# A change to a kernel

A Trainium2 kernel in raw Bass. Each change is traced through the code before it is run; then its result is given, and at the end why.

## The inputs

From the reference program:

~~~python
kernel_name = 'mk_metaformer_d1_conv_nchw256_r4_0c400a'
_drawn_inputs = setup_inputs
def setup_inputs(seed: int=0):
    np.random.seed(seed)
    _w = jnp.asarray
    def _rec_inputs():
        import jax
        import jax.numpy as jnp
        _gk = jax.random.key(seed)
        x = -0.0003957 + 1 * jax.random.normal(jax.random.fold_in(_gk, 1), (16, 64, 56, 56), jnp.float32)
        return x
    x = _rec_inputs()
    def _L0_conv_setup():
        import jax, jax.numpy as jnp
        import numpy as np
        B, C, H, W = (16, 64, 56, 56)
        K = 7
        G = 16
        RR = 4
        CR = C // RR
        EPS = 1e-05
        key = jax.random.key(seed)
        ks = jax.random.split(key, 7)
        s1 = 1.0 / np.sqrt(C)
        s2 = 1.0 / np.sqrt(CR)
        return {'x': jax.random.normal(ks[0], (B, C, H, W), jnp.float32), 'w1': jax.random.uniform(ks[1], (CR, C), jnp.float32, -s1, s1), 'b1': jax.random.uniform(ks[2], (CR,), jnp.float32, -s1, s1), 'gamma': jnp.ones((CR,), jnp.float32), 'beta': jnp.zeros((CR,), jnp.float32), 'w2': jax.random.uniform(ks[3], (K * K * G, CR), jnp.float32, -s2, s2), 'b2': jax.random.uniform(ks[4], (K * K * G,), jnp.float32, -s2, s2)}
    _L0_conv_all = _L0_conv_setup()
    _L0_conv_in = {k: v for k, v in _L0_conv_all.items() if k in ('w1', 'b1', 'gamma', 'beta', 'w2', 'b2')}
    del _L0_conv_all
    def _L0_ffn_setup():
        import jax, jax.numpy as jnp
        import numpy as np
        TOP_K = 2
        key = jax.random.key(seed)
        ks = jax.random.split(key, 4)
        B, L, D, H, E = (8, 1024, 64, 256, 8)
        s = 0.02
        return {'x': jax.random.normal(ks[0], (B, L, D), jnp.float32), 'Wg': jax.random.normal(ks[1], (D, E), jnp.float32) * s, 'bg': jnp.zeros((E,), jnp.float32), 'W1': jax.random.normal(ks[2], (E, D, H), jnp.float32) * s, 'b1': jnp.zeros((E, H), jnp.float32), 'W2': jax.random.normal(ks[3], (E, H, D), jnp.float32) * s, 'b2': jnp.zeros((E, D), jnp.float32)}
    _L0_ffn_all = _L0_ffn_setup()
    _L0_ffn_in = {k: v for k, v in _L0_ffn_all.items() if k in ('Wg', 'bg', 'W1', 'b1', 'W2', 'b2')}
    del _L0_ffn_all
    return {'x': x, 'L0_conv_w1': _L0_conv_in['w1'], 'L0_conv_b1': _L0_conv_in['b1'], 'L0_conv_gamma': _L0_conv_in['gamma'], 'L0_conv_beta': _L0_conv_in['beta'], 'L0_conv_w2': _L0_conv_in['w2'], 'L0_conv_b2': _L0_conv_in['b2'], 'L0_ffn_Wg': _L0_ffn_in['Wg'], 'L0_ffn_bg': _L0_ffn_in['bg'], 'L0_ffn_W1': _L0_ffn_in['W1'], 'L0_ffn_b1': _L0_ffn_in['b1'], 'L0_ffn_W2': _L0_ffn_in['W2'], 'L0_ffn_b2': _L0_ffn_in['b2']}
def setup_inputs(seed=0):
    import zlib
    import numpy as np
    out = dict(_drawn_inputs(seed))
    spreads = {'L0_conv_gamma': (1.0, 0.2),
     'L0_conv_beta': (0.0, 0.1),
     'L0_ffn_bg': (0.0, 0.496),
     'L0_ffn_b1': (0.0, 0.8),
     'L0_ffn_b2': (0.0, 0.368)}
    factors = {'L0_conv_b1': 8.0, 'L0_ffn_Wg': 2.804, 'L0_ffn_W1': 8.0, 'L0_ffn_W2': 7.475}
    for name, (base, spread) in spreads.items():
        noise = np.random.default_rng([zlib.crc32(name.encode()), seed]).standard_normal(out[name].shape)
        drawn = base * np.exp(spread * noise) if base else spread * noise
        out[name] = jnp.asarray(drawn.astype(out[name].dtype))
    for name, factor in factors.items():
        out[name] = (out[name] * factor).astype(out[name].dtype)
    return out
~~~

## The kernel

This version passes the check below. Parts that the changes do not touch are left out, as marked.

~~~python
from contextlib import ExitStack
import concourse.bass as bass
from concourse import mybir
F32 = mybir.dt.float32
F32R = mybir.dt.float32r
I32 = mybir.dt.int32
U32 = mybir.dt.uint32
ALU = mybir.AluOpType
ACT = mybir.ActivationFunctionType
AX_X = mybir.AxisListType.X
P = 128
B, C, H, W = 16, 64, 56, 56
# ... lines 13 to 17 left out
CR = 16
F = CR + 1
E = 8
# ... lines 21 to 23 left out
PARITY = 2
# ... lines 25 to 31 left out
TOKENS = B * HW
# ... lines 33 to 37 left out
BB = BATCH * GROUP
DUOS = E * (E - 1) // 2
TILE_BLOCKS = 3
TILE = TILE_BLOCKS * P
TILES = (TOKENS + DUOS * (TILE - 1)) // TILE
TABLE = 2 * P
# ... lines 44 to 49 left out
PACK = 643
PACK_LO, PACK_W2, PACK_B1, PACK_B2 = HID, 2 * HID, 2 * HID + 2 * C, 2 * HID + 2 * C + 2
GATE_COLS = C + E
WP = 64
MROWS = 7
MF = MROWS * F
BLOCKS = H // MROWS
# ... lines 57 to 75 left out
UNITS_OF = [[(i, [(m, q) for m in STRIP_BLOCKS[r]] if len(STRIP_BLOCKS[r]) == 2
              else [(STRIP_BLOCKS[r][0], q), (STRIP_BLOCKS[r][0], q + 1)])
             for i, r in enumerate(strips) for q in range(0, CH, 3 - len(STRIP_BLOCKS[r]))]
            for strips in STRIP_SETS]
NU = len(UNITS_OF[0])
LAST_UNIT = [max(u for u, (i, _) in enumerate(UNITS_OF[0]) if i == k) for k in range(len(STRIP_SETS[0]))]
XS_H = C * P8 * WP
XS_SIZE = PARITY * H * XS_H
# ... lines 84 to 101 left out
class ExpertTables:
    def __init__(self, nc, kept):
        def sb(name, shape, dt=F32):
            return kept.enter_context(nc.sbuf_tensor("moe_" + name, shape, dt))
        self.gate_rhs = sb("gate_rhs", [P, GATE_COLS])
        self.wg_raw = sb("wg_raw", [P, E])
        self.bg_s = sb("bg_s", [P, E])
        self.rank = sb("rank", [P, E])
# ... lines 110 to 116 left out
        self.token_id = sb("token_id", [P, CHUNKS, GROUP], I32)
        self.steps = sb("steps", [P, E - 2])
        self.tile_no = sb("tile_no", [P, 2])
        self.blank = sb("blank", [P, TILE_BLOCKS, ROW])
def metaformer_block(nc, x, conv_w1, conv_b1, gamma, beta, conv_w2, conv_b2,
                     wg, bg, w1, b1, w2, b2, out):
    xs = nc.dram_tensor("xs", (XS_SIZE + WP,), F32)
    rs = nc.dram_tensor("rs", (H, PARITY, CR, P8, W), F32)
    ones = nc.dram_tensor("ones_rows", (MROWS, BLOCKS * PARITY * P8 * W), F32)
# ... lines 126 to 131 stand in the diff
    with ExitStack() as kept:
        ident = kept.enter_context(nc.sbuf_tensor("ident", [P, P], F32))
        affine = kept.enter_context(nc.sbuf_tensor("affine", [MF, 2], F32))
        pick = kept.enter_context(nc.sbuf_tensor("pick", [MF, PICK0 + 32], F32))
# ... lines 136 to 144 stand in the diff
    STEPS = P8 * UNITS
    PER = 2 * UNITS
    PAIR_ROWS = H // UNITS
    GROUPS = 4
    with ExitStack() as ctx:
        def sb(name, shape, dt=F32):
            return ctx.enter_context(nc.sbuf_tensor(name, shape, dt))
        def ps(name, shape):
            return ctx.enter_context(nc.psum_tensor(name, shape, F32))
        def sem(name):
            return ctx.enter_context(nc.semaphore(name))
# ... lines 156 to 169 left out
        b2_s = sb("b2_s", [P, E])
        whole = sb("whole", [P, DUOS], I32)
        ones = sb("ones", [MROWS * BLOCKS * PARITY, P8 * W])
# ... lines 173 to 229 left out
        tab = tables
        block = ctx.enter_context(nc.Block())
        @block.sync
        def _(sp):
# ... lines 234 to 241 left out
            sp.dma_start(vf[:].rearrange("(p x) -> p x", p=P), zeros[:, :]).then_inc(blanks_done, 16)
            sp.dma_start(xs[XS_SIZE:XS_SIZE + WP].rearrange("(a x) -> a x", a=1),
                         zeros[0:1, 0:WP]).then_inc(blanks_done, 16)
            sp.dma_start(ones_rows.rearrange("j (x w) -> (j x) w", w=P8 * W),
                         ones[:, :]).then_inc(blanks_done, 16)
# ... lines 247 to 275 left out
        def _(pool):
# ... lines 277 to 279 left out
            for i in range(PARITY):
                half = slice(C * i, C * (i + 1))
# ... lines 282 to 324 left out
            pool.memset(pick[:, :], 0.0).then_inc(pick_own, 1)
# ... lines 326 to 357 left out
            for part, shift in ((slice(0, HALF_DUOS), -1.0), (slice(HALF_DUOS, DUOS), -float(HALF_DUOS))):
                pool.tensor_scalar(tab.duo_at[:, part], tab.duo_no[:, part], shift, float(REGION),
                                   ALU.add, ALU.mult).then_inc(counted, 1)
            pool.wait_ge(counted, 5)
            pool.tensor_copy(tab.duo_base[:, 0:HALF_DUOS], tab.duo_at[:, 0:HALF_DUOS]).then_inc(counted, 1)
            pool.tensor_scalar(tab.duo_base[:, HALF_DUOS:], tab.duo_at[:, HALF_DUOS:DUOS], -1.0, None,
                               ALU.add).then_inc(counted, 1)
            pool.wait_ge(counted, 7)
            pool.tensor_scalar(tab.duo_at[:, HALF_DUOS:DUOS], tab.duo_at[:, HALF_DUOS:DUOS], -float(TILE), None,
                               ALU.add).then_inc(counted, 1)
            pool.iota(whole[:, 0:E], pattern=[[-1, E]], base=E, channel_multiplier=0).then_inc(counted, 1)
            pool.iota(whole[:, E:E + 2], pattern=[[P, 2]], base=0, channel_multiplier=1).then_inc(counted, 1)
# ... lines 370 to 372 left out
            pool.tensor_copy(tab.rank[:, :], whole[:, 0:E]).then_inc(counted, 1)
            pool.tensor_copy(tab.tile_no[:, :], whole[:, E:E + 2]).then_inc(counted, 1)
            for n in range(2):
                for half in range(2):
                    pool.dma_start(w1_raw[C * half:C * (half + 1), :].rearrange("c (e n) -> c e n", e=E // 2),
                                   w1[E // 2 * n:E // 2 * (n + 1)].rearrange("e c n -> c e n")).then_inc(w1_in, 16)
# ... lines 379 to 382 left out
                pool.tensor_tensor(w1_lo[:, cols], w1_raw[:, :], w1_hi[:, cols].bitcast(F32),
                                   ALU.subtract).then_inc(w_lo, 1)
# ... lines 385 to 512 left out
        def _(dve):
# ... lines 514 to 525 left out
            def normalise(it, k):
# ... lines 527 to 530 left out
                nc.vector.tensor_tensor(
# ... lines 532 to 534 left out
                    ALU.mult).then_inc(normed, 1)
            def statistics(it, k):
# ... lines 537 to 540 left out
                nc.vector.bn_stats(stats[:, bass.ds(count, 1), :].rearrange("p u s -> p (u s)"),
# ... lines 542 to 556 left out
            nc.vector.tensor_tensor(m2[:, :], mv[:, 0:1], mv[:, 0:1], ALU.mult).then_inc(bn_own, 1)
            dve.wait_ge(bn_own, 2)
            nc.vector.tensor_tensor(mv[:, 1:2], mv[:, 1:2], m2[:, :], ALU.add).then_inc(bn_own, 1)
# ... lines 560 to 562 left out
            nc.vector.tensor_tensor(chan[:, 4:5], chan[:, 0:1], chan[:, 0:1], ALU.mult).then_inc(bn_own, 1)
            dve.wait_ge(bn_own, 5)
            nc.vector.tensor_tensor(chan[:, 2:3], chan[:, 1:2], chan[:, 4:5], ALU.subtract).then_inc(bn_own, 1)
# ... lines 566 to 572 left out
            nc.vector.tensor_tensor(ab[0:CR, 0:1], gb[:, 0:1], chan[:, 4:5], ALU.mult).then_inc(bn_own, 1)
            dve.wait_ge(bn_own, 9)
            nc.vector.tensor_tensor(chan[:, 5:6], chan[:, 0:1], ab[0:CR, 0:1], ALU.mult).then_inc(bn_sqrt, 1)
            dve.wait_ge(bn_sqrt, 3)
            nc.vector.tensor_tensor(ab[0:CR, 1:2], gb[:, 1:2], chan[:, 5:6], ALU.subtract).then_inc(bn_own, 1)
            dve.wait_ge(bn_pe, 2)
            nc.vector.tensor_copy(affine[:, :], var_ps[0:MF, 128:130]).then_inc(bn_own, 1)
            dve.wait_ge(bn_own, 11)
def pieces(n):
    quarter, c = divmod(n, QUARTER_CHUNKS)
    s, par = QUARTERS[quarter]
    at, end = c * CHUNK, (c + 1) * CHUNK
    runs = []
    while at < end:
        i, pos = at // HALF, at % HALF
        size = min(end - at, HALF - pos)
# ... lines 589 to 595 stand in the diff
    tab = tables
    with ExitStack() as ctx:
        def sb(name, shape, dt=F32):
            return ctx.enter_context(nc.sbuf_tensor(name, shape, dt))
        def sem(name):
            return ctx.enter_context(nc.semaphore(name))
# ... lines 602 to 616 left out
        raw = [sb(f"gate_raw{i}", [P, BATCH, GROUP, E]) for i in range(2)]
# ... lines 618 to 620 left out
        logit = sb("gate_logit", [P, BB, E])
        match = sb("gate_match", [P, BB, E])
        first = sb("gate_first", [P, BB, E])
        rest = sb("gate_rest", [P, BB, E])
# ... lines 625 to 630 left out
        upper = sb("gate_upper", [P, BB])
        lower = sb("gate_lower", [P, BB])
        less2 = sb("gate_less2", [P, BB])
        tri = sb("gate_tri", [P, BB])
        duo = sb("gate_duo", [P, BB])
# ... lines 636 to 645 left out
        near = sb("gate_near", [P, DUOS], I32)
# ... lines 647 to 652 left out
        offset = sb("gate_offset", [P, DUOS + 1])
        skip = sb("gate_skip", [P, DUOS])
        down = sb("gate_down", [P, 2])
        spent = sb("gate_spent", [P, 2])
        tail = sb("gate_tail", [P, DUOS])
        tail_i = sb("gate_tail_i", [P, DUOS], I32)
        passed = sb("gate_passed", [P, 2, DUOS])
        jumped = sb("gate_jumped", [P, 2, DUOS])
        duo_of = sb("gate_duo_of", [P, 2])
        over = sb("gate_over", [P, 2, E - 2])
        more = sb("gate_more", [P, 2])
        half = sb("gate_half", [P, 2])
        table = sb("gate_table", [P, 2, 4])
        table_i = sb("gate_table_i", [P, 2, 4], I32)
        r_in = [sem(f"r_in{i}") for i in range(5)]
        r_ready = sem("r_ready")
        x_in = [sem(f"xq_in{i}") for i in range(XR)]
        band_in = [sem(f"band_in{i}") for i in range(BR)]
        x_hi = sem("x_hi")
        x_lo = sem("x_lo")
        b_hi = sem("b_hi")
# ... lines 674 to 694 left out
        placed = sem("gate_placed")
        rows_out = [sem(f"gate_rows_out{i}") for i in range(RR)]
        tab_own = sem("gate_tab_own")
        table_done = sem("gate_table_done")
# ... lines 699 to 704 stand in the diff
            return QUARTERS[t // G]
        def strip_of(t, i):
            return STRIP_SETS[quarter_of(t)[0]][i]
        def raw_uses(slot, upto_strip):
# ... lines 709 to 724 left out
        def _(sp):
            def load_band(t):
# ... lines 727 to 730 left out
                src = bass.AP(vf, g * V_G + (TAP0 + PAD - (MROWS - 1) + BAND_LEAST[s]) * F,
                              [[F, max(KR)], [V_J, K], [1, BN]])
                sp.dma_start(band[t % BR][:, :], src).then_inc(band_in[t % BR], 16)
            def load_maps(t, i):
# ... lines 735 to 744 left out
                sp.dma_start(xq[slot][0:16 * K, :],
                             bass.AP(xs, base, [[XS_H, 16], [1, K], [1, XN]])).then_inc(x_in[slot], 16)
                if i == 0:
                    sp.dma_start(xq[slot][16 * K:17 * K, :],
                                 bass.AP(xs, base + 16 * XS_H, [[1, K], [1, XN]])).then_inc(x_in[slot], 16)
            def store(t):
# ... lines 751 to 753 left out
                for q in range(CH):
                    for i in range(2):
                        dst = co[2 * (2 * q + i) + par, D * g:D * (g + 1), HALF_ROWS * s:HALF_ROWS * (s + 1), :]
# ... lines 757 to 759 left out
            def load_r(part):
                first_block, end, i = R_PARTS[part]
                for j in range(MROWS):
                    top = MROWS * first_block + MROWS - 1 - j
                    sp.dma_start(r_all[F * j:F * j + CR, first_block:end, i, :],
                                 rs[top:MROWS * end:MROWS, i].rearrange("b f p w -> f b (p w)")
                                 ).then_inc(r_in[part], 16)
                sp.dma_start(r_all[CR:MF:F, first_block:end, i, :],
                             ones_rows.rearrange("j (b i x) -> j b i x", b=BLOCKS, i=PARITY)[:, first_block:end, i]
# ... lines 769 to 796 left out
            sp.dma_start(tile_table[:, :].rearrange("(j p) c -> p j c", p=P),
                         table_i[:, :, :]).then_inc(table_out, 16)
# ... lines 799 to 806 left out
        def _(pool):
            def load_r(part):
# ... lines 809 to 814 left out
                pool.dma_start(r_all[CR:MF:F, first_block:end, i, :],
                             ones_rows.rearrange("j (b i x) -> j b i x", b=BLOCKS, i=PARITY)[:, first_block:end, i]
# ... lines 817 to 821 left out
            for b in range(BATCHES):
                pool.wait_ge(placed, b + 1)
                for j in range(BB):
                    pool.indirect_dma_start(
                        out=token_rows[:, :],
                        out_offset=bass.IndirectOffsetOnAxis(ap=index[b % RR][:, j:j + 1], axis=0),
# ... lines 828 to 831 left out
        def _(act):
# ... lines 833 to 843 left out
            def relu(part):
# ... lines 845 to 847 left out
                nc.scalar.activation(now, now, ACT.Relu, scale=affine[:, 0:1],
                                     bias=affine[:, 1:2]).then_inc(r_ready, 1)
# ... lines 850 to 853 left out
            def take_unit(n):
# ... lines 855 to 865 left out
                nc.scalar.activation(raw[b % 2][:, k, :, :], now[:, :, C:C + E], ACT.Copy).then_inc(raw_out, 1)
# ... lines 867 to 873 left out
                nc.scalar.activation(std[:, :], var[b % 2][:, :, :].rearrange("p n j -> p (n j)"),
                                     ACT.Sqrt, bias=eps_t[:, :]).then_inc(std_done, 1)
            def lean_to(b):
                act.wait_ge(gap_done, b + 1)
# ... lines 878 to 886 stand in the diff
                    if R_STEPS[part] == t:
                        relu(part)
                if t + 1 < STEPS:
                    split_band(t + 1)
# ... lines 891 to 898 left out
                if t in rank_at:
                    lean_to(rank_at[t])
            act.wait_ge(tail_done, 1)
            for d in range(HALF_DUOS, DUOS):
# ... lines 903 to 908 stand in the diff
            def filters(t, u):
                i, parts = UNITS_OF[quarter_of(t)[0]][u]
                r, n = strip_of(t, i), GS * t + i
                if u == 0:
# ... lines 913 to 919 left out
                for lot, (m, q) in enumerate(parts):
# ... lines 921 to 934 left out
            def sums(t, i):
# ... lines 936 to 938 left out
                for u, (kind, parts) in enumerate(UNITS_OF[quarter_of(t)[0]]):
                    if kind != i:
                        continue
                    for lot, (m, q) in enumerate(parts):
                        bottom = MROWS * (m % HALF_BLOCKS) + MROWS - 1
                        cols = slice(PICK0 - bottom, PICK0 - bottom + 32)
                        mm = nc.tensor.matmul(o_ps[32 * q:32 * (q + 1), 0:CN], pick[:, cols],
# ... lines 946 to 990 left out
        def _(dve):
            def low_parts(t):
# ... lines 993 to 996 left out
                nc.vector.tensor_tensor(band_lo[t % 2][:, :], band[t % BR][:, :],
                                        band_hi[t % 2][:, :].bitcast(F32), ALU.subtract).then_inc(b_lo, 1)
                dve.wait_ge(x_hi, t + 1)
                nc.vector.tensor_tensor(xq_lo[t % 2][:, :], xq[slot][:, :],
                                        xq_hi[t % 2][:, :].bitcast(F32), ALU.subtract).then_inc(x_lo, 1)
            def weigh(t, u):
# ... lines 1003 to 1009 left out
                nc.vector.tensor_tensor(prod[(NU * t + u) % PR][:, :, :].rearrange("p m (d x) -> p m d x", d=D),
                                        z_ps[(NU * t + u) % 3][0:MF, :, 0:CN].rearrange("p m (d x) -> p m d x", d=D),
                                        by.unsqueeze(2).broadcast_to([MF, 2, D, 2 * W]),
                                        ALU.mult).then_inc(weighted, 1)
            def variance(n):
                dve.wait_ge(squared, n + 1)
                nc.vector.tensor_reduce(var[n // BATCH % 2][:, n % BATCH, :], sq[n % SQ][:, :, :], AX_X,
                                        ALU.add).then_inc(var_done, 1)
# ... lines 1018 to 1020 left out
            def scores(b):
# ... lines 1022 to 1028 left out
                nc.vector.tensor_tensor(logit[:, :, :], raw[b % 2][:, :, :, :].rearrange("p n j e -> p (n j) e"),
                                        wide(rstd), ALU.mult).then_inc(own, 1)
                dve.wait_ge(own, base + 2)
                nc.vector.tensor_tensor(logit[:, :, :], logit[:, :, :],
                                        tab.bg_s[:, :].unsqueeze(1).broadcast_to([P, BB, E]),
                                        ALU.add).then_inc(own, 1)
                dve.wait_ge(own, base + 3)
                nc.vector.tensor_reduce(top1[:, :], logit[:, :, :], AX_X, ALU.max).then_inc(own, 1)
            def first_choice(b):
# ... lines 1038 to 1041 left out
                nc.vector.tensor_tensor(match[:, :, :], match[:, :, :], order, ALU.mult).then_inc(own, 1)
                dve.wait_ge(own, base + 6)
                nc.vector.tensor_reduce(best1[:, :], match[:, :, :], AX_X, ALU.max).then_inc(own, 1)
                dve.wait_ge(own, base + 7)
                nc.vector.tensor_tensor(first[:, :, :], match[:, :, :], wide(best1), ALU.is_equal).then_inc(own, 1)
            def second_choice(b):
                base = b * BATCH_OPS
                dve.wait_ge(own, base + 8)
                nc.vector.scalar_tensor_tensor(rest[:, :, :], first[:, :, :], -3.0e38, logit[:, :, :],
                                               ALU.mult, ALU.add).then_inc(own, 1)
                dve.wait_ge(own, base + 9)
                nc.vector.tensor_reduce(top2[:, :], rest[:, :, :], AX_X, ALU.max).then_inc(own, 1)
# ... lines 1054 to 1056 left out
                nc.vector.tensor_tensor(gap[:, :], top2[:, :], top1[:, :], ALU.subtract).then_inc(gap_done, 1)
                nc.vector.tensor_tensor(match[:, :, :], rest[:, :, :], wide(top2), ALU.is_equal).then_inc(own, 1)
                dve.wait_ge(own, base + 11)
                nc.vector.tensor_tensor(match[:, :, :], match[:, :, :], order, ALU.mult).then_inc(own, 1)
                dve.wait_ge(own, base + 12)
                nc.vector.tensor_reduce(best2[:, :], match[:, :, :], AX_X, ALU.max).then_inc(own, 1)
            def number_duo(b):
                base = b * BATCH_OPS
                dve.wait_ge(own, base + 13)
                nc.vector.tensor_tensor(upper[:, :], best1[:, :], best2[:, :], ALU.max).then_inc(own, 1)
                nc.vector.tensor_tensor(lower[:, :], best1[:, :], best2[:, :], ALU.min).then_inc(own, 1)
                nc.vector.tensor_tensor(side[:, :], best1[:, :], best2[:, :], ALU.is_gt).then_inc(own, 1)
                dve.wait_ge(own, base + 16)
                nc.vector.tensor_scalar(less2[:, :], upper[:, :], -2.0, None, ALU.add).then_inc(own, 1)
                dve.wait_ge(own, base + 17)
                nc.vector.scalar_tensor_tensor(tri[:, :], upper[:, :], -1.0, less2[:, :],
                                               ALU.add, ALU.mult).then_inc(own, 1)
                dve.wait_ge(own, base + 18)
                nc.vector.scalar_tensor_tensor(duo[:, :], tri[:, :], 0.5, lower[:, :],
                                               ALU.mult, ALU.add).then_inc(own, 1)
            def scan(b):
# ... lines 1078 to 1085 left out
                for part, op in ((slice(0, HALF_DUOS), ALU.add), (slice(HALF_DUOS, DUOS), ALU.subtract)):
                    flat = [a[:, part, :].rearrange("p d j -> p (d j)") for a in (upto, tab.restart, hot)]
                    nc.vector.tensor_tensor_scan(flat[0], flat[1], flat[2], 0.0, ALU.mult, op).then_inc(scanned, 1)
            def fill_rows(b):
# ... lines 1090 to 1092 left out
                nc.vector.scalar_tensor_tensor(lean[:, :], side[:, :], -0.5, tanh[:, :],
                                               ALU.add, ALU.mult).then_inc(own, 1)
                dve.wait_ge(cen_out, BATCH * (b + 1))
                nc.vector.tensor_tensor(into[:, :, 0:C], into[:, :, 0:C], wide(rstd, C), ALU.mult).then_inc(own, 1)
                dve.wait_ge(own, base + 21)
                nc.vector.tensor_scalar(into[:, :, ROW_LOW], lean[:, :], -1.0, 0.5, ALU.mult,
                                        ALU.add).then_inc(own, 1)
                nc.vector.tensor_scalar(into[:, :, ROW_HIGH], lean[:, :], 0.5, None, ALU.add).then_inc(own, 1)
                ids = tab.token_id[:, BATCH * b:BATCH * (b + 1), :].rearrange("p n j -> p (n j)")
                nc.vector.tensor_copy(into[:, :, ROW_ID].bitcast(I32), ids).then_inc(own, 1)
            def places(b):
                base = b * BATCH_OPS
                dve.wait_ge(counted, b + 1)
                nc.vector.tensor_tensor(start[:, :], u_ps[:, 0:DUOS], running[:, :], ALU.add).then_inc(own, 1)
                dve.wait_ge(own, base + 26)
                nc.vector.tensor_tensor(running[:, :], u_ps[:, 64:64 + DUOS], running[:, :], ALU.add).then_inc(own, 1)
                nc.vector.tensor_tensor(start[:, :], start[:, :], tab.duo_base[:, :], ALU.add).then_inc(own, 1)
                dve.wait_ge(own, base + 28)
                dve.wait_ge(scanned, 2 * (b + 1))
                nc.vector.tensor_tensor(upto[:, :, :], upto[:, :, :],
                                        start[:, :].unsqueeze(2).broadcast_to([P, DUOS, BB]), ALU.add).then_inc(own, 1)
                dve.wait_ge(own, base + 29)
                nc.vector.tensor_tensor(upto[:, :, :], upto[:, :, :], hot[:, :, :], ALU.mult).then_inc(own, 1)
                dve.wait_ge(own, base + 30)
                nc.vector.tensor_reduce(place[:, :], upto[:, :, :].rearrange("p d j -> p j d"), AX_X,
                                        ALU.add).then_inc(own, 1)
# ... lines 1119 to 1126 left out
            nc.vector.tensor_copy(tab.gate_rhs[:, C:C + E], u_ps[:, 0:E]).then_inc(rhs_ready, 1)
# ... lines 1128 to 1152 left out
            nc.vector.tensor_scalar(signed[:, 0:HALF_DUOS], running[:, 0:HALF_DUOS], 1.0, None,
                                    ALU.add).then_inc(tab_own, 1)
            nc.vector.tensor_scalar(signed[:, HALF_DUOS:], running[:, HALF_DUOS:], -1.0, None,
                                    ALU.add).then_inc(tab_own, 1)
            dve.wait_ge(tab_own, 2)
            nc.vector.tensor_tensor(tail[:, :], signed[:, :], tab.duo_at[:, 0:DUOS], ALU.add).then_inc(tab_own, 1)
            nc.vector.scalar_tensor_tensor(total[:, :], signed[:, :], -1.0, signed[:, :], ALU.mult,
# ... lines 1160 to 1163 left out
            nc.vector.tensor_scalar(near[:, :], total[:, :], 1.0 / TILE, None, ALU.mult).then_inc(tab_own, 1)
# ... lines 1165 to 1167 left out
            nc.vector.scalar_tensor_tensor(short[:, :], nearf[:, :], float(TILE), total[:, :],
                                           ALU.mult, ALU.is_lt).then_inc(tab_own, 1)
            dve.wait_ge(tab_own, 7)
            nc.vector.tensor_tensor(tiles[:, :], nearf[:, :], short[:, :], ALU.add).then_inc(tab_own, 1)
            dve.wait_ge(tab_own, 8)
            nc.vector.tensor_tensor_scan(ends[:, :], tab.every_p[:, 0:DUOS], tiles[:, :], 0.0,
                                         ALU.mult, ALU.add).then_inc(tab_own, 1)
            dve.wait_ge(tab_own, 9)
            nc.vector.tensor_tensor(begin[:, :], ends[:, :], tiles[:, :], ALU.subtract).then_inc(tab_own, 1)
            nc.vector.tensor_tensor(passed[:, :, :], tab.tile_no[:, :].unsqueeze(2).broadcast_to([P, 2, DUOS]),
                                    ends[:, :].unsqueeze(1).broadcast_to([P, 2, DUOS]), ALU.is_ge).then_inc(tab_own, 1)
            dve.wait_ge(tab_own, 10)
            nc.vector.tensor_tensor(begin[:, :], begin[:, :], tab.duo_step[:, :], ALU.mult).then_inc(tab_own, 1)
            dve.wait_ge(tab_own, 12)
            nc.vector.tensor_tensor(offset[:, 0:DUOS], begin[:, :], tab.duo_at[:, 0:DUOS], ALU.add).then_inc(tab_own, 1)
            nc.vector.tensor_copy(offset[:, DUOS:], tab.duo_at[:, DUOS:]).then_inc(tab_own, 1)
            dve.wait_ge(tab_own, 14)
            nc.vector.tensor_tensor(skip[:, :], offset[:, 1:], offset[:, 0:DUOS], ALU.subtract).then_inc(tab_own, 1)
            nc.vector.tensor_reduce(duo_of[:, :], passed[:, :, :], AX_X, ALU.add).then_inc(tab_own, 1)
            dve.wait_ge(tab_own, 15)
# ... lines 1188 to 1196 stand in the diff
                                    ALU.add).then_inc(tab_own, 1)
            dve.wait_ge(tab_own, 17)
# ... lines 1199 to 1224 stand in the diff
    DUAL = CHUNKS // 2
    CT = 3
    sum_at = {5 * d + 4: d for d in range(DUAL)}
    with ExitStack() as ctx:
        def sb(name, shape, dt=F32):
            return ctx.enter_context(nc.sbuf_tensor("exp_" + name, shape, dt))
        def ps(name, shape):
            return ctx.enter_context(nc.psum_tensor("exp_" + name, shape, F32))
        def sem(name):
            return ctx.enter_context(nc.semaphore("exp_" + name))
        spec = sb("spec", [1, TILES, 4], I32)
        xt = [sb(f"xt{i}", [P, TILE_BLOCKS, ROW]) for i in range(XT)]
        pack = [sb(f"pack{i}", [P, 2, PACK]) for i in range(WT)]
        pair = [sb(f"pair{i}", [P, TILE_BLOCKS, 2, C], F32R) for i in range(PT)]
        tok = [sb(f"tok{i}", [P, N], F32R) for i in range(3)]
        hid = [sb(f"hid{i}", [P, N]) for i in range(8)]
        ysb = [sb(f"ysb{i}", [P, N]) for i in range(2)]
        wy = sb("wy", [P, TILE_BLOCKS, 2, C])
# ... lines 1243 to 1250 left out
        pack_in = [sem(f"pack_in{i}") for i in range(WT)]
# ... lines 1252 to 1269 left out
        def _(sp):
            sp.dma_start(spec[:, :, :], tile_table[0:TILES, :].rearrange("(u t) c -> u t c", u=1)).then_inc(spec_in, 16)
            sp.wait_ge(spec_in, 16)
            def load_rows(t):
                row = sp.value_load(spec[0:1, t, 0:1], min_val=0, max_val=SPARE)
                if t >= XT:
                    sp.wait_ge(mix_out[t % 3], (t // 3 - XT // 3 + 1) * TILE_BLOCKS * 16)
                sp.dma_start(xt[t % XT][:, :, :],
# ... lines 1278 to 1291 stand in the diff
                for h in range(2):
                    lanes = slice(C * h, C * (h + 1))
                    for img, at, to, size in pieces(2 * d + h):
                        sp.dma_start(base[lanes, d, to:to + size],
                                     x[img].rearrange("c h w -> c (h w)")[:, at:at + size]).then_inc(base_in, 16)
                        sp.dma_start(conv[d % CT][lanes, to:to + size],
                                     co[img].rearrange("c h w -> c (h w)")[:, at:at + size]
# ... lines 1299 to 1303 left out
            for t in range(1, TILES):
                if t + 2 < TILES:
# ... lines 1306 to 1310 left out
        def _(pool):
            for t in range(TILES):
                pool.wait_ge(mixed_done, t + 1)
                for j in range(TILE_BLOCKS):
                    pool.indirect_dma_start(
                        out=mixed[:, :],
                        out_offset=bass.IndirectOffsetOnAxis(
# ... lines 1318 to 1320 left out
            for i in range(3):
                pool.wait_ge(mix_out[i], len(range(i, TILES, 3)) * TILE_BLOCKS * 16)
        @block.scalar
        def _(act):
# ... lines 1325 to 1329 left out
            def gelu(t, hb):
# ... lines 1331 to 1335 left out
                nc.scalar.activation(hid[n % 8][:, :], h_ps[n % HT][:, 0:N], ACT.Gelu,
                                     bias=pack[t % WT][:, e, PACK_B1 + blk:PACK_B1 + blk + 1]).then_inc(gelu_done, 1)
            def first(t):
# ... lines 1339 to 1341 left out
                nc.scalar.activation(ysb[t % 2][0:C, :], y_ps[t % 2][0:C, 0:N], ACT.Identity,
                                     bias=pack[t % WT][0:C, 0, PACK_B2:PACK_B2 + 1]).then_inc(first_out, 1)
            for t in range(3):
                take_high(t)
            for t in range(TILES + 2):
                for hb in range(4):
                    if t < TILES:
                        gelu(t, hb)
                    if hb == 0 and t + 3 < TILES:
# ... lines 1351 to 1354 left out
        def _(pe):
            def turn(t):
# ... lines 1357 to 1360 left out
                for j in range(TILE_BLOCKS):
                    mm = nc.tensor.transpose(x_ps[:, P * j:P * (j + 1)],
                                             pair[t % PT][:, j, :, :].rearrange("p a c -> p (a c)").bitcast(F32),
                                             ident[:, :])
                mm.then_inc(turned, 1)
            def hidden(t, hb):
# ... lines 1367 to 1373 stand in the diff
                for at, last in ((0, False), (PACK_LO, True)):
                    cols = slice(at + P * blk, at + P * (blk + 1))
                    mm = nc.tensor.matmul(h_ps[n % HT][:, 0:N], pack[t % WT][:, e, cols].bitcast(F32R),
                                          tok[t % 3][:, :], start=not last, stop=last)
                mm.then_inc(h_done, 1)
            def outputs(t):
# ... lines 1380 to 1383 left out
                for blk in range(BLK):
                    for e in range(2):
                        at = PACK_W2 + C * blk
                        mm = nc.tensor.matmul(y_ps[t % 2][C * e:C * (e + 1), 0:N], pack[t % WT][:, e, at:at + C],
# ... lines 1388 to 1390 left out
            def turn_back(t):
# ... lines 1392 to 1395 left out
                for j in range(TILE_BLOCKS):
                    mm = nc.tensor.transpose(t_ps[:, P * j:P * (j + 1)], ysb[t % 2][:, P * j:P * (j + 1)],
                                             ident[:, :])
# ... lines 1399 to 1401 left out
            for t in range(TILES + 2):
                if t < TILES:
                    for hb in range(4):
                        hidden(t, hb)
                if t + 2 < TILES:
                    turn(t + 2)
                if 0 <= t - 1 < TILES:
                    outputs(t - 1)
                if 0 <= t - 2 < TILES:
                    turn_back(t - 2)
        @block.vector
        def _(dve):
            def take_low(t):
                dve.wait_ge(high, t + 1)
                nc.vector.tensor_tensor(pair[t % PT][:, :, 1, :], xt[t % XT][:, :, 0:C],
                                        pair[t % PT][:, :, 0, :].bitcast(F32), ALU.subtract).then_inc(low, 1)
# ... lines 1418 to 1422 left out
            def second(t):
# ... lines 1424 to 1426 left out
                nc.vector.tensor_scalar(ysb[t % 2][C:P, :], y_ps[t % 2][C:P, 0:N],
                                        pack[t % WT][C:P, 1, PACK_B2:PACK_B2 + 1], None,
                                        ALU.add).then_inc(second_out, 1)
            def weigh(t):
# ... lines 1431 to 1433 left out
                by = xt[t % XT][:, :, ROW_LOW:ROW_HIGH + 1].unsqueeze(3).broadcast_to([P, TILE_BLOCKS, 2, C])
                nc.vector.tensor_tensor(wy[:, :, :, :],
                                        t_ps[:, 0:N].rearrange("p (j e c) -> p j e c", e=2, c=C),
                                        by, ALU.mult).then_inc(scaled, 1)
# ... lines 1438 to 1440 left out
                nc.vector.tensor_tensor(mix[t % 3][:, :, :], wy[:, :, 0, :], wy[:, :, 1, :],
                                        ALU.add).then_inc(mixed_done, 1)
            def add_conv(d):
# ... lines 1444 to 1446 left out
                nc.vector.tensor_tensor(base[:, d, :], base[:, d, :], conv[d % CT][:, :],
                                        ALU.add).then_inc(base_done, 1)
# ... lines 1449 to 1463 left out
def merge_stage(nc, mixed, base, ident, out):
    DUAL = CHUNKS // 2
    RING = 4
    with ExitStack() as ctx:
        def sb(name, shape, dt=F32):
            return ctx.enter_context(nc.sbuf_tensor("merge_" + name, shape, dt))
        def sem(name):
            return ctx.enter_context(nc.semaphore("merge_" + name))
# ... lines 1472 to 1514 left out
        def _(dve):
            for d in range(DUAL):
# ... lines 1517 to 1519 left out
                nc.vector.tensor_tensor(res[d % RING][:, :], o_ps[d % 2][:, 0:CHUNK], base[:, d, :],
                                        ALU.add).then_inc(added, 1)
# ... lines 1522 to 1541 left out
~~~

## The check

Each version is built for the chip and then run in the instruction-level simulator with its race detector on. The run must end, and the outputs must be finite and agree with the reference within bounds. A version can fail by a data race, a semaphore race, a deadlock, NaN or inf, wrong values, a read of memory that it has not written, or a refusal by the build. The simulator fills memory that was never written with NaN and refuses most reads of bytes that still belong to an earlier tile.

## Change 1, to the kernel above

~~~diff
--- before.py
+++ after.py
@@ -126,6 +126,7 @@
     vf = nc.dram_tensor("vf", (V_SIZE,), F32)
     co = nc.dram_tensor("co", (B, C, H, W), F32)
     packs = nc.dram_tensor("packs", (E, P, PACK), F32)
+    duo_packs = nc.dram_tensor("duo_packs", (DUOS + 1, P, 2 * PACK), F32)
     token_rows = nc.dram_tensor("token_rows", (SPARE + TILE, ROW), F32)
     tile_table = nc.dram_tensor("tile_table", (TABLE, 4), I32)
     mixed = nc.dram_tensor("mixed", (TOKENS, C), F32)
@@ -136,9 +137,9 @@
         tables = ExpertTables(nc, kept)
         norm_stage(nc, x, conv_w1, conv_b1, gamma, beta, conv_w2, conv_b2, xs, rs, ones, vf,
                    ident, affine, pick, wg, bg, w1, b1, w2, b2, tables, packs, token_rows)
-        conv_gate_stage(nc, x, xs, rs, ones, vf, co, affine, pick, tables, token_rows, tile_table)
+        conv_gate_stage(nc, x, xs, rs, ones, vf, co, affine, pick, tables, packs, duo_packs, token_rows, tile_table)
         base = kept.enter_context(nc.sbuf_tensor("base", [P, CHUNKS // 2, CHUNK], F32))
-        expert_stage(nc, x, co, packs, token_rows, tile_table, mixed, ident, base)
+        expert_stage(nc, x, co, duo_packs, token_rows, tile_table, mixed, ident, base)
         merge_stage(nc, mixed, base, ident, out)
 def norm_stage(nc, x, conv_w1, conv_b1, gamma, beta, conv_w2, conv_b2, xs, rs, ones_rows, vf,
                ident, affine, pick, wg, bg, w1, b1, w2, b2, tables, packs, token_rows):
@@ -589,7 +590,8 @@
         runs.append((PARITY * i + par, HALF * s + pos, at - c * CHUNK, size))
         at += size
     return runs
-def conv_gate_stage(nc, x, xs, rs, ones_rows, vf, co, affine, pick, tables, token_rows, tile_table):
+def conv_gate_stage(nc, x, xs, rs, ones_rows, vf, co, affine, pick, tables, packs, duo_packs, token_rows,
+                    tile_table):
     XN = D * P8 * WP
     XR, PR, BR, XC, SQ, RR = 8, 6, 3, 3, 2, 3
     GS = len(STRIP_SETS[0])
@@ -699,6 +701,7 @@
         table_out = sem("gate_table_out")
         tail_done = sem("gate_tail_done")
         tails_out = [sem(f"gate_tails_out{i}") for i in range(2)]
+        duo_out = sem("gate_duo_out")
         BATCH_OPS = 31
         STEPS = len(QUARTERS) * G
         def quarter_of(t):
@@ -878,9 +881,15 @@
                 if b >= 1:
                     act.wait_ge(own, (b - 1) * BATCH_OPS + 21)
                 nc.scalar.activation(tanh[:, :], gap[:, :], ACT.Tanh, scale=0.5).then_inc(tanh_done, 1)
+            def join_packs(lower, upper, duo):
+                for i, expert in enumerate((lower, upper)):
+                    act.dma_start(duo_packs[duo, :, PACK * i:PACK * (i + 1)], packs[expert]).then_inc(duo_out, 16)
+            duo_list = [(E - 2 - m, E - 1 - i) for m in range(E - 1) for i in range(m + 1)] + [(0, 0)]
             split_band(0)
             split_maps(0)
             for t in range(LAST):
+                if t % 2 == 0 and t // 2 <= DUOS:
+                    join_packs(*duo_list[t // 2], t // 2)
                 if 1 <= t <= STEPS:
                     evacuate(t - 1)
                 for part in range(2):
@@ -903,6 +912,7 @@
                 row = act.value_load(tail_i[0:1, d:d + 1], min_val=0, max_val=SPARE - TILE)
                 act.dma_start(token_rows[bass.ds(row, TILE), :].rearrange("(p j) c -> p j c", p=P),
                               tab.blank[:, :, :]).then_inc(tails_out[1], 16)
+            act.wait_ge(duo_out, 2 * (DUOS + 1) * 16)
             act.wait_ge(tails_out[1], (DUOS - HALF_DUOS) * 16)
         @block.tensor
         def _(pe):
@@ -1188,9 +1198,7 @@
             nc.vector.tensor_tensor(jumped[:, :, :], passed[:, :, :],
                                     skip[:, :].unsqueeze(1).broadcast_to([P, 2, DUOS]), ALU.mult).then_inc(tab_own, 1)
             dve.wait_ge(tab_own, 16)
-            nc.vector.tensor_tensor(over[:, :, :], duo_of[:, :].unsqueeze(2).broadcast_to([P, 2, E - 2]),
-                                    tab.steps[:, :].unsqueeze(1).broadcast_to([P, 2, E - 2]),
-                                    ALU.is_ge).then_inc(tab_own, 1)
+            nc.vector.tensor_copy(table[:, :, 1], duo_of[:, :]).then_inc(tab_own, 1)
             nc.vector.tensor_scalar(down[:, :], duo_of[:, :], float(HALF_DUOS), -2.0, ALU.is_ge,
                                     ALU.mult).then_inc(tab_own, 1)
             nc.vector.tensor_scalar(spent[:, :], duo_of[:, :], float(DUOS), 1.0, ALU.is_ge,
@@ -1199,26 +1207,16 @@
             nc.vector.tensor_reduce(half[:, :], jumped[:, :, :], AX_X, ALU.add).then_inc(tab_own, 1)
             dve.wait_ge(tab_own, 20)
             nc.vector.tensor_tensor(down[:, :], down[:, :], spent[:, :], ALU.add).then_inc(tab_own, 1)
-            nc.vector.tensor_reduce(more[:, :], over[:, :, :], AX_X, ALU.add).then_inc(tab_own, 1)
             dve.wait_ge(tab_own, 22)
             nc.vector.scalar_tensor_tensor(down[:, :], tab.tile_no[:, :], float(TILE), down[:, :],
                                            ALU.mult, ALU.mult).then_inc(tab_own, 1)
+            dve.wait_ge(tab_own, 23)
+            nc.vector.tensor_tensor(half[:, :], half[:, :], down[:, :], ALU.add).then_inc(tab_own, 1)
             dve.wait_ge(tab_own, 24)
-            nc.vector.tensor_tensor(half[:, :], half[:, :], down[:, :], ALU.add).then_inc(tab_own, 1)
-            nc.vector.tensor_scalar(table[:, :, 1], more[:, :], -1.0, float(E - 2), ALU.mult,
-                                    ALU.add).then_inc(tab_own, 1)
-            nc.vector.scalar_tensor_tensor(table[:, :, 3], more[:, :], 1.0, more[:, :], ALU.add,
-                                           ALU.mult).then_inc(tab_own, 1)
+            nc.vector.tensor_scalar(table[:, :, 0], half[:, :], offset[:, 0:1], None, ALU.add).then_inc(tab_own, 1)
             dve.wait_ge(tab_own, 25)
-            nc.vector.tensor_scalar(table[:, :, 0], half[:, :], offset[:, 0:1], None, ALU.add).then_inc(tab_own, 1)
-            dve.wait_ge(tab_own, 27)
-            nc.vector.scalar_tensor_tensor(table[:, :, 2], table[:, :, 3], 0.5, duo_of[:, :], ALU.mult,
-                                           ALU.subtract).then_inc(tab_own, 1)
-            dve.wait_ge(tab_own, 29)
-            nc.vector.tensor_scalar(table[:, :, 2], table[:, :, 2], float(E - 1), None, ALU.add).then_inc(tab_own, 1)
-            dve.wait_ge(tab_own, 30)
             nc.vector.tensor_copy(table_i[:, :, :], table[:, :, :]).then_inc(table_done, 1)
-def expert_stage(nc, x, co, packs, token_rows, tile_table, mixed, ident, base):
+def expert_stage(nc, x, co, duo_packs, token_rows, tile_table, mixed, ident, base):
     XT, WT, HT, PT = 9, 6, 4, 4
     N = TILE
     BLK = HID // P
@@ -1278,14 +1276,13 @@
                              token_rows[bass.ds(row, TILE), :].rearrange("(p j) c -> p j c", p=P)
                              ).then_inc(xt_in[t % XT], 16)
             def load_pack(t):
-                lower = sp.value_load(spec[0:1, t, 1:2], min_val=0, max_val=E - 1)
-                upper = sp.value_load(spec[0:1, t, 2:3], min_val=0, max_val=E - 1)
+                duo = sp.value_load(spec[0:1, t, 1:2], min_val=0, max_val=DUOS)
                 if t >= WT:
                     sp.wait_ge(first_out, t - WT + 1)
                     sp.wait_ge(second_out, t - WT + 1)
-                for i, expert in enumerate((lower, upper)):
-                    sp.dma_start(pack[t % WT][:, i, :], packs[bass.ds(expert, 1), :, :]
-                                 .rearrange("u p n -> (u p) n")).then_inc(pack_in[t % WT], 16)
+                sp.dma_start(pack[t % WT][:, :, :].rearrange("p i n -> p (i n)"),
+                             duo_packs[bass.ds(duo, 1), :, :].rearrange("u p n -> (u p) n")
+                             ).then_inc(pack_in[t % WT], 16)
             def load_base(d):
                 if d >= CT:
                     sp.wait_ge(base_done, d - CT + 1)
@@ -1367,7 +1364,7 @@
                 n = t * 4 + hb
                 if hb == 0:
                     pe.wait_ge(tok_done, t + 1)
-                    pe.wait_ge(pack_in[t % WT], (t // WT + 1) * 2 * 16)
+                    pe.wait_ge(pack_in[t % WT], (t // WT + 1) * 16)
                 if n >= HT:
                     pe.wait_ge(gelu_done, n - HT + 1)
                 e, blk = hb // BLK, hb % BLK
~~~

### Trace

1. Hunks, in the diff's order.
 - `duo_packs`: new DRAM tensor, (29, 128, 1286) F32.
 - Calls and signatures: `conv_gate_stage` gains `packs, duo_packs`; `expert_stage` takes `duo_packs` in place of `packs`.
 - `duo_out`: new semaphore in the gate stage.
 - `join_packs`, `duo_list`: DRAM-to-DRAM copies on the scalar queue, issued at even t of `for t in range(LAST)`.
 - Final wait `act.wait_ge(duo_out, 2 * (DUOS + 1) * 16)`.
 - Table arithmetic: `over` and `more` are no longer computed. Column 1 becomes `duo_of`, the writes of columns 2 and 3 go, and the `tab_own` thresholds are renumbered.
 - `load_pack`: one register and one DMA of [128, 1286].
 - `hidden`: the `pack_in` wait falls to 16 per use.

2. Does `duo_list` use the kernel's numbering? `rank` comes from `iota(... pattern=[[-1, E]], base=E)`, so expert e has order value 8 - e. `duo = 0.5*(upper-1)*(upper-2) + lower` counts from 1. With upper = m + 2 and lower = i + 1, the zero-based number is m(m+1)/2 + i. The experts are 8 - upper = 6 - m and 8 - lower = 7 - i, which is `(E - 2 - m, E - 1 - i)`. First entry: (6, 7). Entry 1 (m=1, i=0): (5, 7). Entry 27 (m=6, i=6): (0, 1). Entry 28: (0, 0).
 The old formula at duo_of = 28 had more = 6, so lower 0 and upper 21 - 28 + 7 = 0, which matches. At duo_of = 0 it gave 6 and 7, matching too.

3. Are all 29 joins issued? The guard takes t = 0, 2, ..., 56. `duo_list[t // 2]` reaches 28 at t = 56. `STEPS = len(QUARTERS) * G`; the reference has G = 16, and the quarters are (s, par) pairs, pointing to 64 steps, although the definitions of `QUARTERS` and `LAST` are left out. At 64 or more, 58 DMAs each add 16, giving 928 = 2 * 29 * 16. Only that total is awaited, so intermediate completions cannot mislead a wait.

4. Is the copied data ready, and are the copies ordered before their readers? `packs` is filled in `norm_stage`; its final waits are left out. It was previously read only two stages later and is now read one stage later. Each stage has its own `nc.Block()`, and no printed line shows `packs` still being written at the norm stage's end. Writes of `duo_packs` go to disjoint places: row `duo`, columns 0..642 or 643..1285. Their readers are in `expert_stage`, after the scalar queue's wait for 928. The DMA page of the Trainium skill makes the full increment the sign that data has landed, and that is what this wait requires. Source and destination are both [128, 643], F32 on both sides, so no cast arises on this hardware-generated path.

5. Do the new `tab_own` thresholds fit? Counting from the printed waits: tiles 8, ends 9, begin 10, passed 11, begin times step 12, offset 13 and 14, skip 15, duo_of 16, jumped 17. Then the column 1 copy is 18, down 19, spent 20, and the half reduction 21.
 - `wait_ge(tab_own, 16)` precedes the copy that reads `duo_of`: covered.
 - `wait_ge(tab_own, 20)` precedes down + spent, which is 22.
 - `wait_ge(tab_own, 22)` precedes the product with `tile_no`, which is 23.
 - `wait_ge(tab_own, 23)` precedes half + down, which is 24.
 - `wait_ge(tab_own, 24)` precedes column 0, which is 25.
 - `wait_ge(tab_own, 25)` precedes the final copy.
 Every threshold is the count of the operation needed. Removing `over` and `more` takes two increments in the middle without leaving a stale wait. No cycle arises here.

6. What does the final copy read? `nc.vector.tensor_copy(table_i[:, :, :], table[:, :, :])` still takes all four columns of `table`, shape [P, 2, 4]. Writers after the change are `table[:, :, 1]` from `duo_of` and `table[:, :, 0]` from `half` plus the offset. The former writers of column 3 (`more * (more + 1)`) and of column 2 (two operations) are all removed. Does another line fill them? `table = sb("gate_table", [P, 2, 4])` is a fresh allocation of this stage, and no memset of it appears in the printed lines or the diff. The earlier kernel wrote all four columns itself and needed none. Some vector lines before this tail are left out, but none shown names `table`.
 So in each partition 4 of the 8 words are read without this tensor ever having written them. They hold either the NaN fill or bytes left by a `norm_stage` tensor. Ordering does not help, since no writer exists.

7. Would those words alter the results? `tile_table` receives them through the `table_i` DMA, and `spec` loads four columns. The printed consumers read `spec[0:1, t, 0:1]` and `spec[0:1, t, 1:2]`. Columns 2 and 3 have no printed reader left, so the outputs would not be poisoned. The fault lies in the read itself, which happens once near the gate stage's end on every schedule.

8. `load_pack`: `duo` lies in 0..28, within the 29 rows and `max_val=DUOS`. The source is [128, 1286], and the destination `pack[t % WT]` viewed as `p (i n)` is contiguous, 2 * 643. One DMA adds 16. Use t = 0 waits for 16; t = 6 in slot 0 waits for 32; t = 5 in slot 5 waits for 16. The reuse guards on `first_out` and `second_out` remain. Any further `pack_in` wait in left-out lines is not judged. The biases at `PACK_B1` and `PACK_B2` keep their per-expert offsets.

9. Weighing. Numbering, semaphores, shapes and slot reuse all close. What remains is the whole-tile read of `table` with two columns left unwritten. It is certain on every schedule and precedes the expert stage. If the bytes are fresh it is a read of never-written memory, which could also show as NaN on the way; if reused, they hold an earlier tensor's data. The forecast is a refused read of unwritten bytes. The remaining chance of a pass rests on the values having no consumer and on the read going unflagged.

Verdict before the run: it reads memory that it has not written, or goes out of bounds (chance of passing: 27 in 100).

### Result

The version read memory that it had not written, or went out of bounds.

~~~text
RuntimeError: Attempt to read data for sbuf tensor gate_table (id: 151) accessed memory that's partially uninitialized
~~~

## Trying a fix

Step 6 found this fault: `gate_table` in the message is `table`, and the final copy of all four columns is the likely refused read. "Partially uninitialized" fits columns 2 and 3. Filling them also keeps the whole chain through `table_i`, `tile_table` and `spec` written.

~~~diff
--- before.py
+++ after.py
@@ -1215,5 +1215,6 @@
             dve.wait_ge(tab_own, 24)
             nc.vector.tensor_scalar(table[:, :, 0], half[:, :], offset[:, 0:1], None, ALU.add).then_inc(tab_own, 1)
-            dve.wait_ge(tab_own, 25)
+            nc.vector.memset(table[:, :, 2:4], 0.0).then_inc(tab_own, 1)
+            dve.wait_ge(tab_own, 26)
             nc.vector.tensor_copy(table_i[:, :, :], table[:, :, :]).then_inc(table_done, 1)
 def expert_stage(nc, x, co, duo_packs, token_rows, tile_table, mixed, ident, base):
~~~

The memset writes columns 2 and 3, and the wait for 26 covers column 0 at 25 and the memset at 26. Column 1 was counted at 18. No space is added. The remaining risk lies beyond the first error: the early read of `packs`, the join count, or a left-out `pack_in` wait that still expects 32 per use. A pass is likely. Chance of passing: 80 in 100.

The patched version passed the check.

The pass confirms that the read was the fault and that 26 suffices before the copy; the patched version was not run on a chip. It answers the check, since every word that the copy reads now has a writer. As far as the printed code shows, the outputs would be the same without it. It gives up one vector instruction for values with no printed reader. Narrowing `table`, `table_i`, `tile_table` and `spec` to two columns would serve too. The forecast's `pack_in` risk guessed at left-out lines.

## Why change 1 failed

The deciding rule comes from the check: a `tensor_copy` may not read bytes that were not written. Before the change the same copy was safe because three operations filled columns 2 and 3: one wrote column 3 and two wrote column 2.

Only the checker objects, as far as the code shows: the surplus words would reach `spec`, where the printed loads take columns 0 and 1 alone. A chip was not run.

The trace in hindsight. The forecast before the run was right, and step 6 decided it. Step 5 gives only part of the count with "Removing `over` and `more` takes two increments in the middle": the copy into column 1 takes the place of `over` as number 18. Five increments go in all: `more`, old column 1, column 3 and two for column 2, so the wait before the final copy falls from 30 to 25. Its printed thresholds are nevertheless right.

Step 3 rested on the left-out `LAST` and a guess at `G`; the patched version keeps the 928 wait and ends, so 29 joins are issued. Step 4 rested on the unprinted end of the norm stage. The message settles step 6's doubt about old bytes: the words counted as uninitialized.

To carry over, when a change removes the writers of some columns of a tile, check every whole-tile read, copy and DMA of it, and narrow the reads or the allocations along that path or fill the columns; this check asks for it even if no later reader uses them.
